# A change to a kernel

A Trainium2 kernel in raw Bass. Each change is traced through the code before it is run; then its result is given, and at the end why.

## The inputs

From the reference program:

~~~python
kernel_name = 'mk_gnn_preln_d4_gnn_r32_9e9c52'
~~~

The reference program's inputs, by name, type and shape:

~~~text
x: float32 [3125, 32]
src: int32 [103125]
dst: int32 [103125]
edge_attr_2: float32 [103125, 2]
edge_attr_3: float32 [103125, 3]
L0_gnn_w: float32 [4, 32, 32]
L0_gnn_fc_w: float32 [1, 64]
L0_gnn_fc_b: float32 [1]
L0_gnn_bias: float32 [32]
L1_gnn_W1_l: float32 [32, 64]
L1_gnn_b1: float32 [64]
L1_gnn_W1_r: float32 [32, 64]
L1_gnn_W2_l: float32 [64, 32]
L1_gnn_b2: float32 [32]
L1_gnn_W2_r: float32 [64, 32]
L2_gnn_g: float32 [32, 96]
L2_gnn_mu: float32 [3, 2]
L2_gnn_sigma: float32 [3, 2]
L2_gnn_root: float32 [32, 32]
L2_gnn_bias: float32 [32]
L3_gnn_stn1_w: float32 [125, 1, 64]
L3_gnn_stn1_b: float32 [64]
L3_gnn_stn2_w: float32 [125, 64, 64]
L3_gnn_stn2_b: float32 [64]
L3_gnn_stn3_w: float32 [64, 64]
L3_gnn_stn3_b: float32 [64]
L3_gnn_stn4_w: float32 [64, 3]
L3_gnn_stn4_b: float32 [3]
L3_gnn_conv_w: float32 [125, 32, 32]
L3_gnn_conv_b: float32 [32]
~~~

## The kernel

This version passes the check below. Parts that the changes do not touch are left out, as marked.

~~~python
from contextlib import ExitStack
import concourse.bass as bass
from concourse import mybir
F32 = mybir.dt.float32
I32 = mybir.dt.int32
BF16 = mybir.dt.bfloat16
ALU = mybir.AluOpType
ACT = mybir.ActivationFunctionType
AX = mybir.AxisListType
P = 128
N = 3125
E = 103125
NB = -(-N // P)
NP = NB * P
NH = NB + 1
HB = 13
STEPS = E // (HB * P) + 1
# ... lines 18 to 22 left out
GROUP = 16
HI = NB * 8
WIDE = NP // 4
# ... lines 26 to 35 left out
        self.per_tile = P // chunk
        self.tiles = self.blocks * block_tiles
# ... lines 38 to 43 left out
class Chain:
    def __init__(self, eng, sem):
        self.eng, self.sem, self.n = eng, sem, 0
    def step(self, ins):
        ins.then_inc(self.sem, 1)
        self.n += 1
        self.eng.wait_ge(self.sem, self.n)
    def put(self, ins):
        ins.then_inc(self.sem, 1)
        self.n += 1
# ... lines 54 to 74 left out
    at, done = whole * width, (whole * P + full * HB) * width
    sp.dma_start(tile[0:full, at:at + HB * width], flat[whole * P * width:done].rearrange("(p f) -> p f", p=full)).then_inc(loaded, 16)
    sp.dma_start(tile[full:full + 1, at:at + left * width], flat[done:E * width].rearrange("(p f) -> p f", p=1)).then_inc(loaded, 16)
def stage_setup(nc, g, ins):
    R = g.R
    with ExitStack() as c:
        sb = lambda name, shape, dt: c.enter_context(nc.sbuf_tensor(name, shape, dt))
        sem = lambda name: new_sem(nc, c, name)
        iota_i = sb("su_iota_i", [P, P], I32)
# ... lines 84 to 100 left out
        with nc.Block() as block:
            @block.gpsimd
            def _(pool):
                nc.gpsimd.iota(iota_i[:], [[1, P]], base=0, channel_multiplier=0).then_inc(iotas, 1)
# ... lines 105 to 112 left out
            def _(dve):
# ... lines 114 to 122 left out
                nc.vector.tensor_copy(g.iota_row[:], iota_i[:])
                ch.step(nc.vector.tensor_copy(g.pidx[:], pidx_i[:]))
                nc.vector.tensor_copy(g.digits[:], iota_i[:].unsqueeze(2).to_broadcast([P, P, HB]))
                nc.vector.tensor_scalar(g.minus_pidx[:], g.pidx[:], -1.0, None, ALU.mult)
                ch.step(nc.vector.tensor_copy(node_f[:], node_i[:]))
                nc.vector.tensor_scalar(g.valid[:], node_f[:, 0:NB], float(N), None, ALU.is_lt)
                nc.vector.tensor_copy(g.node_id[:], node_f[:, 0:NB])
                nc.vector.tensor_scalar(pg_i[:], pidx_i[:], R.shift, None, ALU.logical_shift_right)
                ch.step(nc.vector.tensor_scalar(cg_i[:], iota_i[:], R.shift, None, ALU.logical_shift_right))
                nc.vector.tensor_copy(g.sixteenth[:], pg_i[:])
# ... lines 133 to 136 left out
                nc.vector.tensor_scalar(R.mask[:], g.iota_row[:, 0:R.per_tile], g.sixteenth[:], None, ALU.is_equal)
                nc.vector.tensor_copy(g.ident_bf[:], g.ident[:])
                nc.vector.tensor_scalar(R.mask_t[:], cg_f[0:R.per_tile, :], g.pidx[0:R.per_tile, :], None, ALU.is_equal)
# ... lines 140 to 159 left out
def one_hot(nc, g, to, digit):
    shape = [P, to.shape[1], HB]
    return nc.vector.tensor_tensor(to[:], g.digits[:, 0:shape[1], :], digit.unsqueeze(1).to_broadcast(shape), ALU.is_equal)
def stage_histogram(nc, g):
    keys = ("src",)
    k, two = g.R.key, range(2)
    with ExitStack() as c:
        sb = lambda name, shape, dt: c.enter_context(nc.sbuf_tensor(name, shape, dt))
# ... lines 168 to 170 left out
        lo1 = [sb(f"hi_lo1_{i}", [P, P, HB], BF16) for i in two]
        hi1 = [sb(f"hi_hi1_{i}", [P, NH, HB], BF16) for i in two]
        count = c.enter_context(nc.psum_tensor("hi_count", [P, NH], F32))
        stored, steps, split = sem("hi_stored"), sem("hi_steps"), sem("hi_split")
        onehots, counted = sem("hi_onehots"), sem("hi_counted")
        with nc.Block() as block:
# ... lines 177 to 184 left out
            def _(dve):
# ... lines 186 to 193 left out
                def half(step, slot):
                    cols = bass.ds(step * HB, HB)
                    one_hot(nc, g, lo1[slot], g.lo[k][:, cols])
                    one_hot(nc, g, hi1[slot], g.hi[k][:, cols]).then_inc(onehots, 1)
# ... lines 198 to 206 left out
            def _(pe):
                nc.tensor.matmul(count[:], g.zero_bf[:], g.zero_bf[:, 0:NH], start=True, stop=False)
                with pe.Fori(0, STEPS // 2) as i:
                    for slot in two:
                        pe.wait_ge(onehots, i * 2 + (slot + 1))
                        for j in range(HB):
                            last = nc.tensor.matmul(count[:], lo1[slot][:, :, j], hi1[slot][:, :, j], start=False, stop=False)
                        last.then_inc(counted, 1)
                nc.tensor.matmul(count[:], g.zero_bf[:], g.zero_bf[:, 0:NH], start=False, stop=True).then_inc(counted, 1)
def stage_starts(nc, g, o):
    with ExitStack() as c:
        sb = lambda name, shape, dt: c.enter_context(nc.sbuf_tensor(f"{name}_{o.name}", shape, dt))
# ... lines 219 to 225 left out
        ps_in = c.enter_context(nc.psum_tensor(f"st_ps_in_{o.name}", [P, NB], F32))
        ps_tot = c.enter_context(nc.psum_tensor(f"st_ps_tot_{o.name}", [P, NB], F32))
        steps, needed, summed = sem("st_steps"), sem("st_needed"), sem("st_summed")
        with nc.Block() as block:
            @block.vector
            def _(dve):
# ... lines 232 to 235 left out
                ch.step(nc.vector.scalar_tensor_tensor(o.inv_degree[:], deg, 1.0, o.inv_degree[:], ALU.min, ALU.mult))
                ch.step(nc.vector.tensor_scalar(tmp_i[:], deg, float(o.chunk - 1), None, ALU.add))
                ch.step(nc.vector.tensor_scalar(tmp_i[:], tmp_i[:], o.shift, None, ALU.logical_shift_right))
                ch.step(nc.vector.tensor_copy(need[:], tmp_i[:]))
                ch.step(nc.vector.scalar_tensor_tensor(need[:], need[:], 0.0, g.valid[:], ALU.max, ALU.mult))
# ... lines 241 to 243 left out
                ch.step(nc.vector.tensor_tensor_scan(upto[:], g.ones[:, 0:NB], total[:], 0.0, ALU.mult, ALU.add))
# ... lines 245 to 247 left out
                ch.step(nc.vector.tensor_scalar(o.slot0[:, 0:NB], start[:], float(o.chunk), None, ALU.mult))
                ch.step(nc.vector.tensor_add(marked[:], start[:], need[:]))
                ch.step(nc.vector.tensor_scalar(marked[:], marked[:], -1.0, 0.0, ALU.add, ALU.max))
                ch.step(nc.vector.tensor_copy(o.last[:], marked[:]))
                ch.step(nc.vector.tensor_scalar(marked[:], need[:], 1.0, -PAD_START, ALU.min, ALU.mult))
                ch.step(nc.vector.tensor_scalar(marked[:], marked[:], PAD_START, None, ALU.add))
# ... lines 254 to 265 left out
def stage_sort(nc, g, o):
    W = o.words
    A = W - 1
    with ExitStack() as c:
        sb = lambda name, shape, dt: c.enter_context(nc.sbuf_tensor(f"so_{o.name}_{name}", shape, dt))
        ps = lambda name, shape: c.enter_context(nc.psum_tensor(f"so_{o.name}_{name}", shape, F32))
        sem = lambda name: new_sem(nc, c, f"so_{o.name}_{name}")
        two = range(2)
        row = [sb(f"row{i}", [P, P * HB], I32) for i in two]
# ... lines 275 to 277 left out
        lo1 = [sb(f"lo1{i}", [P, P, HB], BF16) for i in two]
        hi1 = [sb(f"hi1{i}", [P, NH, HB], BF16) for i in two]
        same = sb("same", [P, HB, P], BF16)
        rank = [sb(f"rank{i}", [P, HB], F32) for i in two]
        counts = sb("counts", [P, NH, HB + 1], F32)
# ... lines 283 to 286 left out
        part_i = sb("part_i", [P, HB], I32)
# ... lines 288 to 294 left out
        looks_read, placed, taken = sem("looks_read"), sem("placed"), sem("taken")
# ... lines 296 to 301 left out
        with nc.Block() as block:
# ... lines 303 to 322 left out
            def _(dve):
                ch = Chain(dve, steps)
                def digits(step, b, turn, first):
                    cols = bass.ds(step * HB, HB)
                    dve.wait_ge(row_in[b], turn * 16 + 16)
                    one_hot(nc, g, lo1[b], g.lo[o.key][:, cols])
                    one_hot(nc, g, hi1[b], g.hi[o.key][:, cols]).then_inc(onehots, 1)
                    keys = row[b][:].rearrange("p (e j) -> p e j", j=HB)
                    for j in range(HB):
                        last = nc.vector.scalar_tensor_tensor(same[:, j, :], keys[:, :, j], g.key_f[o.key][:, bass.ds(step * HB + j, 1)],
                                                              g.before[:], ALU.is_equal, ALU.mult, accum_out=rank[b][:, j:j + 1])
# ... lines 334 to 336 left out
                    nc.vector.tensor_copy(counts[:, :, 0], before)
                    ch.step(nc.vector.tensor_copy(counts[:, :, 1:HB + 1], ps_hist[b][:].rearrange("p j k -> p k j")))
                    flat = lambda t: t[:].rearrange("p k j -> p (k j)")
                    nc.vector.tensor_tensor_scan(flat(table[b]), flat(g.later), flat(counts), 0.0, ALU.mult, ALU.add).then_inc(tables, 1)
                    dve.wait_ge(tables, step + 1)
                def places(step, b, turn, first):
                    cols = bass.ds(step * HB, HB)
# ... lines 344 to 346 left out
                    ch.step(nc.vector.tensor_reduce(slot[:], pick[:], AX.X, ALU.add))
                    ch.step(nc.vector.tensor_add(slot_i[:], slot[:], rank[b][:]))
                    nc.vector.tensor_scalar(part_i[:], slot_i[:], P - 1, None, ALU.bitwise_and)
# ... lines 350 to 352 left out
                    nc.vector.scalar_tensor_tensor(place[b][:], part_i[:], float(o.tiles), tile_i[:], ALU.mult, ALU.add)
                    nc.vector.tensor_copy(rec[b][:, :, 0], g.key_i[o.other][:, cols])
                    nc.vector.tensor_copy(rec[b][:, :, 1:W].bitcast(F32),
                                          g.attr[o.attr][:, bass.ds(step * (HB * A), HB * A)].rearrange("p (j a) -> p j a", a=A)).then_inc(placed, 1)
                digits(0, 0, 0, True)
                digits(1, 1, 0, False)
                places(0, 0, 0, True)
                ch.restart()
                digits(2, 0, 1, False)
                places(1, 1, 0, True)
                with dve.Fori(1, half - 1) as i:
                    ch.restart()
                    for b in two:
                        digits(i * 2 + (b + 1), 1 - b, i + b, False)
                        places(i * 2 + b, b, i, False)
                ch.restart()
                digits(STEPS - 1, 1, half - 1, False)
# ... lines 370 to 372 left out
            def _(pe):
                def histograms(step, b):
                    pe.wait_ge(onehots, step + 1)
                    for j in range(HB):
                        last = nc.tensor.matmul(ps_hist[b][:, j, :], lo1[b][:, :, j], hi1[b][:, :, j], start=True, stop=True)
# ... lines 378 to 412 left out
            def _(pool):
                mark_first_chunks(pool, g, o, marked)
                bound = pool.to_reg(o.slots - 1)
                with pool.Fori(0, half) as i:
                    for b in two:
                        pool.wait_ge(placed, i * 2 + (b + 1))
                        pool.sem_inc(taken, 1)
# ... lines 420 to 432 left out
def stage_spread(nc, g, name, rows, width, marks, to, scattered=None, by_word=False):
    o = g.R
    per = o.chunks // P
    with ExitStack() as c:
        sb = lambda nm, shape: c.enter_context(nc.sbuf_tensor(f"{name}_{nm}", shape, F32))
        ps = lambda nm, shape: c.enter_context(nc.psum_tensor(f"{name}_{nm}", shape, F32))
# ... lines 439 to 446 left out
        goes_on_t, held_t, before = sb("goes_on_t", [width, P]), sb("held_t", [width, P + 1]), sb("before", [P, width])
# ... lines 448 to 453 left out
        with nc.Block() as block:
# ... lines 455 to 467 left out
            def _(dve):
                ch = Chain(dve, steps)
                dve.wait_ge(loaded, 32)
                ch.put(nc.vector.memset(held_t[:, 0:1], 0.0))
                ch.step(nc.vector.tensor_reduce(whole[:], keep[:], AX.X, ALU.min))
                ch.put(nc.vector.tensor_copy(goes_on[:], whole[:].to_broadcast([P, width])))
                for k in range(width):
                    ch.put(nc.vector.tensor_tensor_scan(spread[:, :, k], keep[:], marked[:, :, k], 0.0, ALU.mult, ALU.add))
# ... lines 476 to 479 left out
                nc.vector.tensor_tensor_scan(held_t[:, 1:P + 1], goes_on_t[:], ps_ends[:], 0.0, ALU.mult, ALU.add).then_inc(held, 1)
                dve.wait_ge(back, 1)
                ch.step(nc.vector.tensor_copy(before[:], ps_before[:]))
                for k in range(width):
                    nc.vector.tensor_tensor_scan(spread[:, :, k], keep[:], marked[:, :, k], before[:, k:k + 1],
                                                 ALU.mult, ALU.add).then_inc(spreads, 1)
# ... lines 486 to 492 left out
def collect_rows(pool, o, sums, to, got, blocks=range(NB)):
# ... lines 494 to 497 left out
def stage_collect(nc, g, name, o, sums, to, ahead=None):
# ... lines 499 to 507 left out
def stage_dense(nc, g, name, src, k, width, dst, weight_parts, collect=None):
    per = P // k
# ... lines 510 to 512 left out
    RING = 3
    blocks = lambda q: min(per, NB - q * per)
    with ExitStack() as c:
        sb = lambda nm, shape, dt=F32: c.enter_context(nc.sbuf_tensor(f"{name}_{nm}", shape, dt))
        sem = lambda nm: new_sem(nc, c, f"{name}_{nm}")
        wide = sb("wide", [per * k, per * width])
        cols = sb("cols", [per * k, groups, P])
        ps_t = [c.enter_context(nc.psum_tensor(f"{name}_ps_t{i}", [per * k, wave, P], F32)) for i in range(RING)]
        ps_o = [c.enter_context(nc.psum_tensor(f"{name}_ps_o{i}", [P, wave, per * width], F32)) for i in range(RING)]
        zeroed, loaded, turned, copied, done, taken = (
            sem(n) for n in ("zeroed", "loaded", "turned", "copied", "done", "taken"))
        with nc.Block() as block:
# ... lines 525 to 538 left out
            def _(dve):
                nc.vector.memset(wide[:], 0.0).then_inc(zeroed, 1)
                flat = dst[:].rearrange("p b w -> p (b w)")
                for n, qs in enumerate(waves):
# ... lines 543 to 551 left out
                    last.then_inc(taken, 1)
            @block.tensor
            def _(pe):
# ... lines 555 to 562 left out
                def products(n):
                    pe.wait_ge(copied, n + 1)
                    if n >= RING:
                        pe.wait_ge(taken, n - RING + 1)
                    for at, q in enumerate(waves[n]):
                        m = blocks(q)
                        last = nc.tensor.matmul(ps_o[n % RING][:, at, 0:m * width], cols[0:m * k, q, :], wide[0:m * k, 0:m * width],
# ... lines 570 to 579 left out
            def _(act):
                for n, qs in enumerate(waves):
                    act.wait_ge(turned, n + 1)
                    full = [q for q in qs if blocks(q) == per]
                    if full:
                        last = nc.scalar.copy(cols[:, full[0]:full[-1] + 1, :], ps_t[n % RING][:, 0:len(full), :])
                    if len(full) < len(qs):
                        words = blocks(qs[-1]) * k
                        last = nc.scalar.copy(cols[0:words, qs[-1], :], ps_t[n % RING][0:words, len(full), :])
                    last.then_inc(copied, 1)
def layernorm(ch, nc, g, t, out, act):
    b3 = lambda ap: ap.unsqueeze(2).to_broadcast([P, NB, F])
    ch.step(nc.vector.tensor_reduce(t.mean[:], g.x[:], AX.X, ALU.add))
    ch.step(nc.vector.tensor_scalar(t.mean[:], t.mean[:], 1.0 / F, None, ALU.mult))
    ch.step(nc.vector.tensor_sub(t.centred[:], g.x[:], b3(t.mean[:])))
    ch.step(nc.vector.tensor_mul(t.square[:], t.centred[:], t.centred[:]))
    ch.step(nc.vector.tensor_reduce(t.var[:], t.square[:], AX.X, ALU.add))
    ch.step(nc.vector.tensor_scalar(t.var[:], t.var[:], 1.0 / F, EPS_LN, ALU.mult, ALU.add))
# ... lines 598 to 602 left out
class NormBuffers:
    def __init__(self, nc, c, name):
        sb = lambda nm, shape: c.enter_context(nc.sbuf_tensor(f"{name}_{nm}", shape, F32))
# ... lines 606 to 609 left out
def stage_attention_inputs(nc, g, ins):
    with ExitStack() as c:
        sb = lambda name, shape, dt=F32: c.enter_context(nc.sbuf_tensor(name, shape, dt))
# ... lines 613 to 618 left out
        with nc.Block() as block:
# ... lines 620 to 632 left out
            def _(dve):
                ch = Chain(dve, steps)
                dve.wait_ge(loaded, 80)
                for half in range(2):
                    ch.step(nc.vector.tensor_mul(prod[:], w[:], fc[:, half * F:(half + 1) * F].unsqueeze(1).to_broadcast([F, 4, F])))
                    ch.step(nc.vector.tensor_reduce(g.att_w[:, half * 4:half * 4 + 4], prod[:], AX.X, ALU.add))
def stage_attention_tables(nc, g, ins):
    with ExitStack() as c:
        sb = lambda name, shape, dt=F32: c.enter_context(nc.sbuf_tensor(name, shape, dt))
        sem = lambda name: new_sem(nc, c, name)
        row = sb("a1_row", [P, NB, FAR])
        off = sb("a1_off", [P, NB])
        steps, made, stored = sem("a1_steps"), sem("a1_made"), sem("a1_stored")
        with nc.Block() as block:
# ... lines 647 to 652 left out
            def _(dve):
# ... lines 654 to 657 left out
                ch.step(nc.vector.tensor_scalar(off[:], g.valid[:], BIG, -BIG, ALU.mult, ALU.add))
                ch.step(nc.vector.tensor_add(row[:, :, F + 1:F + 5], g.att[:, :, 4:8], off[:].unsqueeze(2).to_broadcast([P, NB, 4])))
                dve.sem_inc(made, 1)
def stage_attention_spline(nc, g, weights, sums64):
    o = g.R
    C8, S, V = o.per_tile, o.chunk, o.vb
    W, parts = 4 * (F + 1), V // P
    with ExitStack() as c:
        sb = lambda name, shape, dt=F32: c.enter_context(nc.sbuf_tensor(f"at_{name}", shape, dt))
        sem = lambda name: new_sem(nc, c, f"at_{name}")
        two = range(2)
# ... lines 669 to 678 left out
        sums = sb("sums", [F + 1, 4, TB, C8])
# ... lines 680 to 682 left out
        both = sb("both", [F + 1, 4, 2, V])
        factor, decay = both[:, :, 0, :], both[:, :, 1, :]
        run = [sb(f"run{b}", [F + 1, 4, V]) for b in two]
        rows = [sb(f"rows{b}", [P, parts, W]) for b in two]
        bank = [c.enter_context(nc.psum_tensor(f"at_bank{k}", [P, 512], F32)) for k in range(8)]
# ... lines 688 to 698 left out
        steps, taken, terms = sem("steps"), sem("taken"), sem("terms")
# ... lines 700 to 708 left out
        with nc.Block() as block:
            @block.sync
            def _(sp):
# ... lines 712 to 724 left out
                def factors(n, b, turn):
                    cols = bass.ds(n * V, V)
# ... lines 727 to 729 left out
                    sp.dma_start(keep[b][:], o.keep[cols].rearrange("(a v) -> a v", a=1).to_broadcast([4, V])).then_inc(line_in[b], 16)
                    sp.wait_ge(made, n + 1)
                    sp.dma_start(g.factor[:, :, cols], pair[b][:]).then_inc(factors_out[b], 16)
                    sp.wait_ge(factors_out[b], turn * 16 + 16)
                    sp.dma_start(both[:], g.factor[:, :, cols].unsqueeze(0).to_broadcast([F + 1, 4, 2, V])).then_inc(factors_in, 16)
# ... lines 735 to 743 left out
            def _(pool):
                def gather(i, b, reused=True):
# ... lines 746 to 749 left out
                    pool.sem_inc(taken, 1)
# ... lines 751 to 808 left out
            def _(dve):
                dve.sem_inc(shifts, 1)
                ch = Chain(dve, steps)
                def join(n, b, first):
# ... lines 813 to 818 left out
                    for h in range(4):
                        ch.put(nc.vector.tensor_tensor_scan(run[b][:, h, :], decay[:, h, :],
                                                            sums[:, h, :, :].rearrange("f t c -> f (t c)"),
                                                            run[1 - b][:, h, V - 1:V], ALU.mult, ALU.add))
                    ch.wait()
                    dve.sem_inc(scanned, 1)
                def factors(n, b, turn):
                    dve.wait_ge(line_in[b], turn * 32 + 32)
                    ch.step(nc.vector.tensor_scalar(fade[b], keep[b][:], 1.0e38, -1.0e38, ALU.mult, ALU.add))
                    ch.step(nc.vector.tensor_tensor_scan(upto[b][:], fade[b], line[b], upto[1 - b][:, V - 1:V], ALU.add, ALU.max))
                    nc.vector.tensor_sub(line[b], line[b], upto[b][:]).then_inc(differences, 1)
                    ch.put(nc.vector.tensor_sub(fade[b][:, 0:1], upto[1 - b][:, V - 1:V], upto[b][:, 0:1]))
# ... lines 831 to 834 left out
                ch.put(nc.vector.memset(run[1][:], 0.0))
                ch.step(nc.vector.memset(upto[1][:], 0.0))
                sl.begin_vector(dve, ch)
                def one(n, b, turn, first=False, second=False):
# ... lines 839 to 841 left out
                    ch.step(nc.vector.scalar_tensor_tensor(leaky[:], score[:], 0.2, score[:], ALU.mult, ALU.max))
# ... lines 843 to 869 left out
            def _(act):
# ... lines 871 to 877 left out
                def store_rows(n, b, turn):
                    act.wait_ge(rows_turned, n + 2)
                    act.wait_ge(rows_out[b], turn * 16 + 16)
                    nc.scalar.copy(rows[b][:], ps_rows).then_inc(rows_copied, 1)
                    act.wait_ge(rows_copied, n + 2)
                    act.dma_start(g.att_sums[bass.ds(n * V, V), :].rearrange("(q p) w -> p q w", p=P), rows[b][:]).then_inc(rows_out[b], 16)
                def one(n, b, turn, first=False):
                    act.wait_ge(far_in[b], turn * (16 * TB) + 16 * TB)
                    act.wait_ge(turned, n + 1)
                    nc.scalar.copy(term[:], far[b][:, :, F + 1:F + 5]).then_inc(terms, 1)
# ... lines 888 to 894 left out
                    for k in two:
                        half = slice(k * (TB // 2), (k + 1) * (TB // 2))
                        last = nc.scalar.copy(sums[:, :, half, :].rearrange("f h t c -> f t h c"), ps_sum[k])
# ... lines 898 to 919 left out
def stage_attention_mean(nc, g, got, normed):
    with ExitStack() as c:
        weight = c.enter_context(nc.sbuf_tensor("am_weight", [P, NB, 4], F32))
        steps = new_sem(nc, c, "am_steps")
        with nc.Block() as block:
            @block.vector
            def _(dve):
# ... lines 927 to 930 left out
                ch.step(nc.vector.scalar_tensor_tensor(weight[:], g.degree[g.R.key][:, 0:NB].unsqueeze(2).to_broadcast([P, NB, 4]), 1.0,
                                                       weight[:], ALU.min, ALU.mult))
                ch.step(nc.vector.tensor_mul(normed[:].rearrange("p b (h f) -> p b h f", f=F), v[:, :, :, 0:F],
                                             weight[:].unsqueeze(3).to_broadcast([P, NB, 4, F])))
class Spline:
    def __init__(self, nc, c, g, name, fin, fout, sums, near=None, shared=None):
        o = g.R
        self.nc, self.g, self.o, self.fin, self.fout, self.sums = nc, g, o, fin, fout, sums
        self.near, self.shared = near, shared
        self.C8, self.V = o.per_tile, o.vb
# ... lines 941 to 953 left out
        sb = lambda nm, shape, dt=F32: c.enter_context(nc.sbuf_tensor(f"{name}_{nm}", shape, dt))
# ... lines 955 to 976 left out
        self.rows = sb("rows", [P, self.parts, fout])
# ... lines 978 to 985 left out
    def banks(self, c, name):
        ps = lambda nm, shape: c.enter_context(self.nc.psum_tensor(f"{name}_{nm}", shape, F32))
# ... lines 988 to 1003 left out
    def begin_vector(self, dve, ch):
        nc = self.nc
        ends = 3.0e38
        for k, (lo, hi) in enumerate(((ends, 0.0), (-ends, 0.0), (0.0, 0.0), (0.0, -ends), (0.0, ends))):
            nc.vector.memset(self.lows[:, k:k + 1], float(k - 1))
            nc.vector.memset(self.highs[:, k:k + 1], float(k + 1))
# ... lines 1010 to 1022 left out
    def points(self, dve, ch, m, b, turn, first=False):
# ... lines 1024 to 1026 left out
        if self.near is not None:
# ... lines 1028 to 1033 left out
            ch.step(nc.vector.tensor_scalar(self.pos[:], self.pos[:], 4.0, None, ALU.mult))
        else:
            ch.step(nc.vector.tensor_scalar(self.pos[:], pseudo, 4.0, None, ALU.mult))
# ... lines 1037 to 1042 left out
        ch.put(nc.vector.tensor_sub(up[:], x, wide(self.lows[:])))
        ch.step(nc.vector.tensor_sub(down[:], wide(self.highs[:]), x))
        ch.put(nc.vector.tensor_tensor(up[:], up[:], wide(self.floor[:]), ALU.max))
# ... lines 1046 to 1051 left out
        for k in range(2):
            if k == 1 or not first:
                dve.wait_ge(self.products, m * TB + (1 - (1 - k) * self.HT))
            ts = slice(k * self.HT, (k + 1) * self.HT)
# ... lines 1056 to 1063 left out
        if self.fin == 1:
            ch.step(nc.vector.tensor_scalar(far[:, :, 0], self.rec[b][:, :, 0], float(N), None, ALU.is_lt))
# ... lines 1066 to 1075 left out
    def scan(self, dve, ch, m):
# ... lines 1077 to 1080 left out
        nc.vector.tensor_tensor_scan(self.run[:], self.keep[:], self.ps_out[:], self.carry[:], ALU.mult, ALU.add).then_inc(self.scanned, 1)
# ... lines 1082 to 1093 left out
    def outer_products(self, pe, m, third=None):
        ring = len(self.ps_outer)
        for t in range(TB):
# ... lines 1097 to 1105 left out
            for r in range(self.RG):
                part = slice(r * self.KR, (r + 1) * self.KR)
# ... lines 1108 to 1144 left out
    def copy_products(self, act, m):
        act.wait_ge(self.made, m + 1)
        if self.fin == 1:
            act.wait_ge(self.products, m * TB + (TB + 1))
            for k, bank in enumerate(self.ps_outer):
                cols = slice(k * self.bank * self.C8, (k * self.bank + bank.shape[1]) * self.C8)
                last = self.nc.scalar.copy(self.outer[:, :, cols].rearrange("k f (t c) -> k t f c", c=self.C8), bank[:])
            last.then_inc(self.outers, 1)
            return
        for q in range(TB // self.BT):
            act.wait_ge(self.products, m * TB + (q * self.BT + self.BT + 1))
            cols = slice(q * self.BT * self.C8, (q + 1) * self.BT * self.C8)
            to = self.outer[:, :, cols].rearrange("k f (t r c) -> k t f r c", r=self.RG, c=self.CR)
            for r in range(self.RG):
                self.nc.scalar.copy(to[:, :, :, r, :], self.ps_outer[q % len(self.ps_outer)][r][:]).then_inc(self.outers, 1)
    def store_rows(self, act, m):
        act.wait_ge(self.turned, m + 2)
        act.wait_ge(self.out, m * 16 + 16)
        self.nc.scalar.copy(self.rows[:], self.ps_by_chunk[:]).then_inc(self.copied, 1)
# ... lines 1164 to 1169 left out
def stage_spline_gathered(nc, g, name, weights, fin, fout, sums, table, near):
    with ExitStack() as c:
        sl = Spline(nc, c, g, name, fin, fout, sums, near=near)
        sl.banks(c, name)
        steps, taken = new_sem(nc, c, f"{name}_steps"), new_sem(nc, c, f"{name}_taken")
# ... lines 1175 to 1177 left out
        with nc.Block() as block:
# ... lines 1179 to 1191 left out
            def _(pool):
                def gather(i, b):
                    pool.wait_ge(sl.loaded[b], i * sl.loads + sl.loads)
                    pool.sem_inc(taken, 1)
# ... lines 1196 to 1232 left out
                def step(n, nxt, turn):
                    sl.outer_products(pe, n)
                    if nxt is not None:
                        sl.near_shifts(pe, n + 1, nxt, turn)
                    sl.through_weights(pe, n)
                    sl.turn(pe, n)
# ... lines 1239 to 1251 left out
def stage_spline_ones(nc, g, name, weights, fin, fout, sums, scattered):
    with ExitStack() as c:
# ... lines 1254 to 1256 left out
        o, two = g.R, range(2)
        first, rest = range(min(2, sl.XS)), range(2, sl.XS)
        with nc.Block() as block:
# ... lines 1260 to 1277 left out
            def _(dve):
# ... lines 1279 to 1285 left out
                nc.vector.tensor_scalar(g.near[:, :, 0:4], g.att[:, :, 0:4], g.fc_b[:], None, ALU.add).then_inc(near_made, 1)
# ... lines 1287 to 1309 left out
            def _(act):
                sl.begin_scalar(act)
                sl.copy_products(act, 0)
                with act.Fori(1, o.blocks) as n:
                    sl.copy_products(act, n)
                    sl.store_rows(act, n - 1)
                sl.store_rows(act, o.blocks - 1)
                sl.end_scalar(act)
def stage_adjacency(nc, g, collect):
    o = g.R
    groups = o.tiles // GROUP
# ... lines 1321 to 1326 stand in the diff
        sem = lambda name: new_sem(nc, c, f"ad_{name}")
        two = range(2)
        rec = sb("rec", [P, o.tiles, o.words], I32)
# ... lines 1330 to 1342 stand in the diff
        out_low, out_high = sem("out_low"), sem("out_high")
        stored = [sem(f"stored{b}") for b in two]
        collected = rows_sem(nc, "ad_collected")
        with nc.Block() as block:
            @block.gpsimd
            def _(pool):
                nc.gpsimd.iota(iota_i[:], [[1, HI]], base=0, channel_multiplier=0).then_inc(iotas, 1)
                collect_rows(pool, *collect, collected)
            @block.sync
            def _(sp):
                sp.dma_start(rec[:].rearrange("p t w -> p (t w)"), o.rec.rearrange("(p t) w -> p (t w)", p=P)).then_inc(loaded, 16)
                sp.dma_start(node_f[:], g.near_chunk[4].rearrange("(g c) -> c g", c=P),
                             allow_slow_non_contiguous=True).then_inc(nodes_in, 16)
                for h in range(4):
                    sp.dma_start(g.near_rows.rearrange("(t h) c -> h t c", h=4)[h], g.near_chunk[h].rearrange("(t c) -> t c", c=o.per_tile)).then_inc(near_out, 16)
                for b in two:
                    sp.sem_inc(stored[b], 16)
                with sp.Fori(0, groups // 2) as i:
                    for b in two:
                        n = i * 2 + b
                        sp.wait_ge(out_low, n + 1)
                        sp.wait_ge(out_high, n + 1)
                        sp.dma_start(g.adjacent[bass.ds(n * P, P), :], by_chunk[b][:].rearrange("p k l -> p (k l)")).then_inc(stored[b], 16)
                for b in two:
                    sp.wait_ge(stored[b], 16 * (groups // 2) + 16)
                sp.wait_ge(near_out, 64)
            @block.vector
            def _(dve):
# ... lines 1371 to 1382 stand in the diff
                    nc.vector.tensor_tensor(lo1[b][:], digits[:], lo[:, cols].unsqueeze(1).to_broadcast(shape), ALU.is_equal)
                    for j in range(GROUP):
                        last = nc.vector.tensor_scalar(cell1[b][:, j, :], cells[:], cell[:, bass.ds(n * GROUP + j, 1)], None, ALU.is_equal)
                    last.then_inc(onehots, 1)
                def evacuate(n, b, turn):
                    dve.wait_ge(turned, n * 2 + 1)
                    dve.wait_ge(stored[b], turn * 16 + 16)
                    nc.vector.tensor_copy(by_chunk[b][:, 0:cut, :], ps_half[0][:, 0:cut, :]).then_inc(out_low, 1)
                for b in two:
                    one_hots(b, b)
                with dve.Fori(0, groups // 2 - 1) as i:
                    for b in two:
                        n = i * 2 + b
                        dve.wait_ge(counted, n * sets + sets)
                        one_hots(n + 2, b)
                        evacuate(n, b, i)
                for b in two:
                    evacuate(groups - 2 + b, b, groups // 2 - 1)
                dve.wait_ge(nodes_in, 16)
                nc.vector.tensor_copy(g.chunk_node[:], node_f[:])
            @block.tensor
            def _(pe):
                def products(n, b, first=False):
                    pe.wait_ge(onehots, n + 1)
# ... lines 1407 to 1415 stand in the diff
                        if h == 0:
                            pe.wait_ge(taken, n * sets + sets)
                        if not first:
                            pe.wait_ge(out, n)
                        for k in range(at, to):
                            last = nc.tensor.transpose(ps_half[h][:, k - at, :], counts[b][:, k, :], g.ident_bf[:])
                        last.then_inc(turned, 1)
                products(0, 0, first=True)
                products(1, 1)
                transposes(0, 0, first=True)
                with pe.Fori(0, groups // 2 - 1) as i:
                    for b in two:
                        products(i * 2 + (b + 2), b)
                        transposes(i * 2 + (b + 1), 1 - b)
                transposes(groups - 1, 1)
            @block.scalar
            def _(act):
                def copy_sets(n, b, first=False):
                    if not first:
                        act.wait_ge(turned, n * 2 - 2)
# ... lines 1436 to 1443 stand in the diff
                    nc.scalar.copy(by_chunk[b][:, cut:NB, :], ps_half[1][:, 0:NB - cut, :]).then_inc(out_high, 1)
                copy_sets(0, 0, first=True)
                copy_sets(1, 1, first=True)
                evacuate(0, 0, 0)
                with act.Fori(0, groups // 2 - 1) as i:
                    for b in two:
                        copy_sets(i * 2 + (b + 2), b)
                        evacuate(i * 2 + (b + 1), 1 - b, i + b)
                evacuate(groups - 1, 1, groups // 2 - 1)
class HeldCounts:
    def __init__(self, nc, c, g, name, groups):
        self.g, self.groups = g, list(groups)
        self.tile = c.enter_context(nc.sbuf_tensor(f"{name}_counts", [P, len(self.groups), NP], BF16))
# ... lines 1457 to 1460 left out
def stage_neighbours(nc, g, name, table, to, beside=None, degree=None, held=(), collect=None, scatter=None):
    o = g.R
    groups = o.tiles // GROUP
    RING = 4
    others = [n for n in range(groups) if not any(n in h.groups for h in held)]
    W, BANK = 3 * F + 1, 512
# ... lines 1467 to 1470 left out
    with ExitStack() as c:
        sb = lambda nm, shape, dt=F32: c.enter_context(nc.sbuf_tensor(f"{name}_{nm}", shape, dt))
# ... lines 1473 to 1475 left out
        rows = work[:, 0:groups * F].rearrange("p (n f) -> p n f", f=F)
        rest = work[:, groups * F:(groups + most) * F].rearrange("p (n f) -> p n f", f=F)
        sums = work[0:W, :]
        parts = sb("parts", [P, groups, W + 1], BF16)
        counts = [sb(f"counts{b}", [P, NP], BF16) for b in range(RING)]
        fold = sb("fold", [W, F + 1])
        ps_sum = [c.enter_context(nc.psum_tensor(f"{name}_ps_sum{k}", [P, BANK], F32)) for k in range(banks)]
        ps_fold = c.enter_context(nc.psum_tensor(f"{name}_ps_fold", [P, BANK], F32))
# ... lines 1484 to 1489 left out
        with nc.Block() as block:
# ... lines 1491 to 1501 left out
            def _(sp):
                if extra:
                    extra.load(sp)
                for m, n in enumerate(others):
                    if m >= RING:
                        sp.wait_ge(used, m - RING + 1)
                    sp.dma_start(counts[m % RING][:], g.adjacent[n * P:(n + 1) * P, :]).then_inc(counts_in[m % RING], 16)
            @block.vector
            def _(dve):
# ... lines 1511 to 1513 left out
                ch.put(nc.vector.memset(parts[:, :, 3 * F:], 1.0))
                ch.step(nc.vector.memset(fold[:], 0.0))
                for k in range(3):
                    ch.put(nc.vector.tensor_copy(fold[k * F:(k + 1) * F, 0:F], g.ident[k * F:(k + 1) * F, k * F:(k + 1) * F]))
# ... lines 1518 to 1530 left out
                for k in range(1, banks, 2):
                    cols = slice(k * BANK, min((k + 1) * BANK, NP))
                    dve.wait_ge(done, k + 1)
                    nc.vector.tensor_copy(sums[:, cols], ps_sum[k][0:W, 0:cols.stop - cols.start]).then_inc(copied_d, 1)
                for k, (at, end) in enumerate(((0, per_fold), (per_fold, NB))):
                    of = (ps_fold, ps_sum[0])[k][:, 0:(end - at) * (F + 1)].rearrange("p (b w) -> p b w", w=F + 1)
                    dve.wait_ge(folded, k + 1)
                    ch.put(nc.vector.tensor_copy(to[:, at:end, :], of[:, :, 0:F]))
                    if degree is not None:
                        ch.put(nc.vector.tensor_copy(degree[:, at:end], of[:, :, F]))
                ch.wait()
                if degree is not None:
# ... lines 1543 to 1545 left out
                    ch.step(nc.vector.scalar_tensor_tensor(inv[:], degree[:], 1.0, inv[:], ALU.min, ALU.mult))
            @block.tensor
            def _(pe):
                wave = 0
                for n in range(groups):
# ... lines 1551 to 1553 left out
                    if n in others:
                        m = others.index(n)
                        pe.wait_ge(counts_in[m % RING], 16 * (m // RING) + 16)
                        of = counts[m % RING]
# ... lines 1558 to 1562 left out
                    for k in range(banks):
                        cols = slice(k * BANK, min((k + 1) * BANK, NP))
                        last = nc.tensor.matmul(ps_sum[k][0:W, 0:cols.stop - cols.start], parts[:, n, 0:W], of[:, cols],
# ... lines 1566 to 1581 left out
            def _(act):
                if extra:
                    extra.scalar(act)
                for k in range(0, banks, 2):
                    cols = slice(k * BANK, min((k + 1) * BANK, NP))
                    act.wait_ge(done, k + 1)
                    nc.scalar.copy(sums[:, cols], ps_sum[k][0:W, 0:cols.stop - cols.start]).then_inc(copied_a, 1)
class EdgeWeights:
    def __init__(self, nc, c, g, ins):
        self.nc, self.g, self.ins = nc, g, ins
        self.mu_in, self.sigma_in = ins["L2_gnn_mu"], ins["L2_gnn_sigma"]
        sb = lambda nm, shape, dt=F32: c.enter_context(nc.sbuf_tensor(f"ew_{nm}", shape, dt))
        sem = lambda nm: new_sem(nc, c, f"ew_{nm}")
        self.mu, self.scale, self.diff = sb("mu", [P, 3, 2]), sb("scale", [P, 3, 2]), sb("diff", [P, STEPS * HB, 2])
        self.part_i, self.part_f = self.diff[:, :, 0].bitcast(I32), self.diff[:, :, 1]
# ... lines 1597 to 1602 left out
        last = (STEPS - 1) * HB
# ... lines 1604 to 1614 left out
    def vector(self, dve, ch):
        nc, g, scale, diff, b3 = self.nc, self.g, self.scale, self.diff, [P, STEPS * HB, 2]
        dve.wait_ge(self.edges_in, 48 * len(self.edges))
        ch.put(nc.vector.tensor_scalar(g.edge_src[:], self.src[:], float(N), None, ALU.min))
        ch.step(nc.vector.tensor_scalar(self.part_i, self.dst[:], 2, None, ALU.logical_shift_right))
        ch.step(nc.vector.tensor_copy(g.edge_row[:], self.part_i))
        ch.step(nc.vector.tensor_scalar(self.part_i, self.dst[:], 3, None, ALU.bitwise_and))
        ch.step(nc.vector.tensor_copy(self.part_f, self.part_i))
        for k in range(4):
            ch.put(nc.vector.tensor_scalar(g.edge_of4[:, :, k], self.part_f, float(k), None, ALU.is_equal))
        dve.wait_ge(self.loaded, 32)
        ch.step(nc.vector.tensor_mul(scale[:], scale[:], scale[:]))
        ch.step(nc.vector.tensor_scalar(scale[:], scale[:], 1e-15, None, ALU.add))
# ... lines 1628 to 1640 left out
def stage_messages(nc, g, name, table, to):
    half, two = STEPS // 2, range(2)
    COLS = WIDE // 2
    chunks = -(-WIDE // P)
    with ExitStack() as c:
        sb = lambda nm, shape, dt=F32: c.enter_context(nc.sbuf_tensor(f"{name}_{nm}", shape, dt))
        ps = lambda nm, shape: c.enter_context(nc.psum_tensor(f"{name}_{nm}", shape, F32))
        sem = lambda nm: new_sem(nc, c, f"{name}_{nm}")
        iota_i, iota = sb("iota_i", [P, WIDE], I32), sb("iota", [P, WIDE])
# ... lines 1650 to 1655 left out
        sums, turned_rows = sb("sums", [P, WIDE]), sb("turned_rows", [P, chunks, P])
# ... lines 1657 to 1659 left out
        iotas, steps, indexed, mixes, ready, summed, all_in, copied, turned, out, stored, taken = (
            sem(n) for n in ("iotas", "steps", "indexed", "mixes", "ready", "summed", "all_in", "copied", "turned", "out", "stored", "taken"))
        with nc.Block() as block:
            @block.gpsimd
            def _(pool):
                nc.gpsimd.iota(iota_i[:], [[1, WIDE]], base=0, channel_multiplier=0).then_inc(iotas, 1)
                with pool.Fori(0, half) as i:
                    for b in two:
                        pool.wait_ge(indexed, i * 2 + (b + 1))
                        pool.sem_inc(taken, 1)
# ... lines 1670 to 1673 left out
            def _(dve):
# ... lines 1675 to 1677 left out
                def one_hots(step, b):
                    for j in range(HB):
                        last = nc.vector.tensor_scalar(row1[b][:, j, :], iota[:], g.edge_row[:, bass.ds(step * HB + j, 1)], None, ALU.is_equal)
                    ch.put(last)
                def mix(step, b, turn):
                    cols = bass.ds(step * HB, HB)
                    dve.wait_ge(gathered[b], turn * (16 * HB) + 16 * HB)
                    rows3 = got[b][:].rearrange("p t (k f) -> p t k f", k=3)
                    ch.step(nc.vector.tensor_mul(rows3, rows3, g.edge_gauss[:, cols, :].unsqueeze(3).to_broadcast([P, HB, 3, F])))
# ... lines 1687 to 1689 left out
                    nc.vector.tensor_mul(of4[b][:], mixed[:].unsqueeze(2).to_broadcast(b4),
                                         g.edge_of4[:, cols, :].unsqueeze(3).to_broadcast(b4)).then_inc(ready, 1)
                for b in two:
                    index_of(b, b)
                ch.put(nc.vector.memset(zero[:], 0.0))
                dve.wait_ge(iotas, 1)
                ch.step(nc.vector.tensor_copy(iota[:], iota_i[:]))
# ... lines 1697 to 1718 left out
                ch.put(nc.vector.tensor_copy(turned_rows[:, 4:full, :], ps_turn[1][:, 0:full - 4, :]))
# ... lines 1720 to 1722 left out
            def _(pe):
# ... lines 1724 to 1737 left out
                for q in range(chunks):
                    cols = min(P, WIDE - q * P)
                    last = nc.tensor.transpose(ps_turn[q // 4][0:cols, q % 4, :], sums[:, q * P:q * P + cols], g.ident[:])
# ... lines 1741 to 1743 left out
            def _(act):
                for k in two:
                    act.wait_ge(all_in, k + 1)
                    nc.scalar.copy(sums[:, k * COLS:(k + 1) * COLS], ps_sum[k][:]).then_inc(copied, 1)
# ... lines 1748 to 1759 left out
def stage_nodes(nc, g, name, rows, work, stores=(), collect=None, ahead=None):
# ... lines 1761 to 1795 left out
def layers(nc, g, ins, out):
    bc = lambda ap, width: ap.unsqueeze(1).to_broadcast([P, NB, width])
    per_node = lambda ap, width: ap.unsqueeze(2).to_broadcast([P, NB, width])
    def elu(ch, act, to, tmp):
        ch.step(nc.vector.tensor_scalar(tmp, to, 0.0, None, ALU.min))
        act(tmp, ACT.Exp)
        ch.step(nc.vector.tensor_scalar(tmp, tmp, -1.0, None, ALU.add))
        ch.step(nc.vector.scalar_tensor_tensor(to, to, 0.0, tmp, ALU.max, ALU.add))
    def scope():
        c = ExitStack()
        return c, (lambda name, shape: c.enter_context(nc.sbuf_tensor(name, shape, F32)))
# ... lines 1807 to 1809 left out
    c, sb = scope()
# ... lines 1811 to 1828 left out
    with c0:
        g.into = sb0("into", [P, NB, F])
        c, sb = scope()
        with c:
            g.edge_src = c.enter_context(nc.sbuf_tensor("edge_src", [P, STEPS * HB], I32))
# ... lines 1834 to 1837 left out
            held = HeldCounts(nc, c1, g, "held", range(g.R.tiles // GROUP)[4::5][:14])
            c2, sb2 = scope()
            with c2:
# ... lines 1841 to 1844 left out
                def work(ch, rows, act, t):
                    ch.step(nc.vector.scalar_tensor_tensor(g.x[:], mean[:], 0.25, g.x[:], ALU.mult, ALU.add))
# ... lines 1847 to 1897 left out
        c, sb = scope()
# ... lines 1899 to 1927 left out
def build(nc, ins, out):
    g = Shared()
    g.R = Order("r", 16, 4, 37, TB)
    with ExitStack() as c:
        dram = lambda name, shape, dt=F32: nc.dram_tensor(name, shape, dt, kind="Internal").ap()
        sb = lambda name, shape, dt=F32: c.enter_context(nc.sbuf_tensor(name, shape, dt))
        g.pad_lo = {"src": dram("pad_lo_src", [EP], BF16)}
        g.pad = {"src": dram("pad_src", [EP], I32)}
        for o, key, other, attr in ((g.R, "src", "dst", "edge_attr_3"),):
# ... lines 1937 to 1940 left out
            o.mask = sb(f"mask_{o.name}", [P, o.per_tile])
# ... lines 1942 to 1945 left out
        V = g.R.chunks
        g.att_table, g.near_chunk = dram("att_table", [NP, FAR]), dram("near_chunk", [5, V])
        tall = 4 * g.R.tiles
        g.near_rows, g.top = dram("near_rows", [tall, g.R.per_tile]), dram("top", [tall, g.R.per_tile])
# ... lines 1950 to 1958 left out
        g.R.mask_t = sb("mask_t", [g.R.per_tile, P])
        g.iota_row, g.pidx, g.minus_pidx = sb("iota_row", [P, P]), sb("pidx", [P, 1]), sb("minus_pidx", [P, 1])
        g.ident, g.below, g.before = sb("ident", [P, P]), sb("below", [P, P]), sb("before", [P, P])
# ... lines 1962 to 1964 left out
        g.node_id, g.sixteenth = sb("node_id", [P, NB]), sb("sixteenth", [P, 1])
        g.ident_bf = sb("ident_bf", [P, P], BF16)
        g.chunk_node = sb("chunk_node", [P, g.R.tiles // GROUP], I32)
# ... lines 1968 to 1972 left out
        with ExitStack() as cs:
            sbs = lambda name, shape, dt=F32: cs.enter_context(nc.sbuf_tensor(name, shape, dt))
            cols = STEPS * HB
            g.key_f = {"src": sbs("key_f_src", [P, cols])}
            g.lo, g.hi = {"src": sbs("lo_src", [P, cols], BF16)}, {"src": sbs("hi_src", [P, cols], BF16)}
            g.attr = {"edge_attr_3": sbs("attr_3", [P, cols * 3])}
            g.key_i = {k: sbs(f"key_i_{k}", [P, cols], I32) for k in ("src", "dst")}
            g.later = sbs("later", [P, NH, HB + 1])
            g.digits = sbs("digits", [P, P, HB], BF16)
# ... lines 1982 to 2009 left out
~~~

## The check

Each version is built for the chip and then run in the instruction-level simulator with its race detector on. The run must end, and the outputs must be finite and agree with the reference within bounds. A version can fail by a data race, a semaphore race, a deadlock, NaN or inf, wrong values, a read of memory that it has not written, or a refusal by the build. The simulator fills memory that was never written with NaN and refuses most reads of bytes that still belong to an earlier tile.

## Change 1, to the kernel above

~~~diff
--- before.py
+++ after.py
@@ -1321,6 +1321,8 @@
     assert groups % 2 == 0 and o.per_tile * GROUP == P
     SET = 4
     sets = GROUP // SET
+    HALF, CH = 2, o.per_tile // 2
+    cells_of = NB * CH
     cut = 16
     with ExitStack() as c:
         sb = lambda name, shape, dt: c.enter_context(nc.sbuf_tensor(f"ad_{name}", shape, dt))
@@ -1330,13 +1332,14 @@
         part_i = sb("part_i", [P, o.tiles], I32)
         lo, cell = sb("lo", [P, o.tiles], BF16), sb("cell", [P, o.tiles], F32)
         iota_i = sb("iota_i", [P, HI], I32)
-        digits, cells = sb("digits", [P, P, GROUP], BF16), sb("cells", [P, HI], BF16)
+        digits, cells = sb("digits", [P, P, GROUP], BF16), sb("cells", [P, cells_of], BF16)
         node_f = sb("node_f", [P, groups], F32)
+        upper, quarter = sb("upper", [P, 1], F32), sb("quarter", [P, 1], F32)
         lo1 = [sb(f"lo1{b}", [P, P, GROUP], BF16) for b in two]
-        cell1 = [sb(f"cell1{b}", [P, GROUP, HI], BF16) for b in two]
+        cell1 = [sb(f"cell1{b}", [P, GROUP, cells_of], BF16) for b in two]
         counts = [sb(f"counts{b}", [P, NB, P], BF16) for b in two]
         by_chunk = [sb(f"by_chunk{b}", [P, NB, P], BF16) for b in two]
-        ps_set = [c.enter_context(nc.psum_tensor(f"ad_ps_set{k}", [P, SET, 256], F32)) for k in two]
+        ps_set = [c.enter_context(nc.psum_tensor(f"ad_ps_set{k}", [P, HALF, SET, P], F32)) for k in two]
         ps_half = [c.enter_context(nc.psum_tensor(f"ad_ps_half{k}", [P, 16, P], BF16)) for k in two]
         loaded, iotas, steps, nodes_in, near_out = sem("loaded"), sem("iotas"), sem("steps"), sem("nodes_in"), sem("near_out")
         onehots, counted, taken, turned = sem("onehots"), sem("counted"), sem("taken"), sem("turned")
@@ -1371,12 +1374,14 @@
                 ch = Chain(dve, steps)
                 dve.wait_ge(iotas, 1)
                 ch.put(nc.vector.tensor_copy(digits[:], iota_i[:, 0:P].unsqueeze(2).to_broadcast([P, P, GROUP])))
-                ch.put(nc.vector.tensor_copy(cells[:], iota_i[:]))
+                ch.put(nc.vector.tensor_copy(cells[:], iota_i[:, 0:cells_of]))
+                ch.step(nc.vector.tensor_scalar(upper[:], g.sixteenth[:], float(CH), float(CH), ALU.is_ge, ALU.mult))
+                ch.put(nc.vector.tensor_sub(quarter[:], g.sixteenth[:], upper[:]))
                 dve.wait_ge(loaded, 16)
                 ch.step(nc.vector.tensor_scalar(part_i[:], rec[:, :, 0], P - 1, None, ALU.bitwise_and))
                 ch.step(nc.vector.tensor_copy(lo[:], part_i[:]))
                 ch.step(nc.vector.tensor_scalar(part_i[:], rec[:, :, 0], 7, None, ALU.logical_shift_right))
-                ch.step(nc.vector.tensor_scalar(cell[:], part_i[:], float(o.per_tile), g.sixteenth[:], ALU.mult, ALU.add))
+                ch.step(nc.vector.tensor_scalar(cell[:], part_i[:], float(CH), quarter[:], ALU.mult, ALU.add))
                 def one_hots(n, b):
                     cols = bass.ds(n * GROUP, GROUP)
                     shape = [P, P, GROUP]
@@ -1407,9 +1412,12 @@
                     for k in range(sets):
                         if not (first and k < 2):
                             pe.wait_ge(taken, n * sets + (k - 1))
-                        for j in range(SET):
-                            last = nc.tensor.matmul(ps_set[k % 2][:, j, 0:HI], lo1[b][:, :, k * SET + j], cell1[b][:, k * SET + j, :],
-                                                    start=True, stop=True)
+                        for m in range(SET * HALF):
+                            r = m % HALF
+                            j = m // HALF
+                            rows = slice(r * (P // HALF), (r + 1) * (P // HALF))
+                            last = nc.tensor.matmul(ps_set[k % 2][:, r, j, 0:cells_of], lo1[b][rows, :, k * SET + j],
+                                                    cell1[b][rows, k * SET + j, :], start=True, stop=True)
                         last.then_inc(counted, 1)
                 def transposes(n, b, first=False):
                     for h, (at, to, out) in enumerate(((0, cut, out_low), (cut, NB, out_high))):
@@ -1436,8 +1444,8 @@
                     for k in range(sets):
                         act.wait_ge(counted, n * sets + (k + 1))
                         cols = slice(k * SET * o.per_tile, (k + 1) * SET * o.per_tile)
-                        nc.scalar.copy(counts[b][:, :, cols].rearrange("p k (j c) -> p j k c", c=o.per_tile),
-                                       ps_set[k % 2][:, :, 0:HI].rearrange("p j (k c) -> p j k c", c=o.per_tile)).then_inc(taken, 1)
+                        nc.scalar.copy(counts[b][:, :, cols].rearrange("p k (j r c) -> p r j k c", r=HALF, c=CH),
+                                       ps_set[k % 2][:, :, :, 0:cells_of].rearrange("p r j (k c) -> p r j k c", c=CH)).then_inc(taken, 1)
                 def evacuate(n, b, turn):
                     act.wait_ge(turned, n * 2 + 2)
                     act.wait_ge(stored[b], turn * 16 + 16)
~~~

### Trace

1. The diff, hunk by hunk.
- Hunk 1 adds `HALF = 2`, `CH = o.per_tile // 2`, `cells_of = NB * CH`.
- Hunk 2 shrinks `cells` and `cell1` from `HI` to `cells_of` columns, adds `upper` and `quarter` ([P, 1] fp32), and reshapes `ps_set` from [P, SET, 256] to [P, HALF, SET, P] fp32.
- Hunk 3 (VectorE) copies `iota_i[:, 0:cells_of]` into `cells`, writes `upper` and `quarter`, and builds `cell` from `CH` and `quarter`; two more increments land on `steps`.
- Hunk 4 (TensorE) replaces 4 matmuls over 128 partitions by 8 over 64 partitions, writing `ps_set[k % 2][:, r, j, 0:cells_of]`; `counted` still gets one increment per set.
- Hunk 5 (ScalarE) changes both access patterns of the copy from `ps_set` into `counts[b]`; `taken` still gets one increment per set.

2. Constants. `NB = 25`, `HI = 200`. The assert `o.per_tile * GROUP == P` with `GROUP = 16` gives `per_tile = 8`, so `CH = 4`, `cells_of = 100`, `sets = 4`. `g.sixteenth` is copied from `pg_i = pidx_i >> R.shift`; `Order("r", 16, 4, 37, TB)` suggests shift 4, hence values 0..7, which the old formula `block * 8 + sixteenth < 200` also needs. Lines 133 to 136 are left out.

3. Does the smaller cell index still place each count? `upper = (sixteenth >= 4) * 4`, `quarter = sixteenth - upper`. Partition 0: sixteenth 0, quarter 0, r = 0. Partition 63: 3, quarter 3, r = 0. Partition 64: 4, upper 4, quarter 0, r = 1. Partition 127: 7, quarter 3, r = 1. Rows 0..63 are r = 0 and rows 64..127 are r = 1, so the old index is r * 4 + quarter. The new cell is block * 4 + quarter, at most 24 * 4 + 3 = 99. A block of 25 or more gives 100 or more and matches no column, as it gave 200 or more before. `cells` holds 0..99, exact in bf16. The arithmetic is equivalent.

4. Are the new VectorE instructions ordered? `upper` goes through `ch.step`, which waits for all increments so far, before `tensor_sub` reads it. `quarter` is a `ch.put`; the next step, `ch.step(... bitwise_and)`, waits for a count that includes that put, three instructions before `quarter[:]` is read as a pointer scalar. `g.sixteenth` was written in `stage_setup` and was already read in this block. Both inputs of `tensor_sub` start at partition 0, and all of these operands are fp32 in SBUF. Closed by the step after `dve.wait_ge(loaded, 16)`.

5. Which banks do the matmuls write? `ps_set[k]` is 2 × 4 × 128 × 4 = 4096 bytes per partition, the same as 4 × 256 × 4 before. The offset of `[r, j]` is r × 2048 + j × 512 bytes, with 400 bytes written. Trips: m = 0 is (r 0, j 0) at 0; m = 1 is (r 1, j 0) at 2048; m = 4 is (r 0, j 2) at 1024; m = 7 is (r 1, j 3) at 3584..3984. The Trainium skill, "PSUM — Partial Sum Buffer", warns that two row tiles must not write one bank at the same time. Here row tile 0 writes only the first bank of the tensor and row tile 64 only the second, given a bank-aligned start; the old layout, with 1024-byte slices that must not cross a bank, and the four tensors of 4096 bytes filling all 8 banks, force that alignment: `ps_half` is 16 × 128 × 2 = 4096 bytes twice, total 16384. No bank sees two row tiles. Across sets, k and k + 1 use different tensors.

6. Written-bits and operands. Every matmul has `start=True, stop=True`, so nothing accumulates and a cleared bank loses only bits, not data. `lo1[b][rows, :, k * SET + j]` is [64, 128] and `cell1[b][rows, ..., :]` is [64, 100], both bf16, both starting at partition 0 or both at 64. The Trainium skill, "TensorE: Matmul & The Clock Gate", allows row positions 0/32/64/96 matching the operands' start partitions. The output is [128, 100] from PSUM partition 0, inside one bank. Legal.

7. Does one increment of `counted` cover all eight matmuls? `last` is m = 7. The page cited in step 6 states that matmuls start and end in program order even across row groups, and that a single increment on the last is sound. Counts by hand: n = 0, k = 0 raises `counted` to 1 and ScalarE waits for `0 * 4 + 1`; n = 0, k = 2 waits `taken >= 1`, the copy of set 0 out of `ps_set[0]`; n = 1, k = 0 waits `taken >= 3`, the copy of (0, 2), again `ps_set[0]`; the last set waits for `n * 4 + 2`, the copy two sets back. One copy now reads both banks of its tensor, as before, and increments once. The semaphore arithmetic is unchanged and closes.

8. Is every byte the copy reads written? It reads `[:, r, j, 0:100]` for both r and all four j; step 5 writes exactly those. Columns 100..127 of each slice are never read. Destination column within `cols` is j × 8 + r × 4 + c, equal to the old j × 8 + sixteenth. All 32 columns of all 25 blocks are written. Closed.

9. How many dimensions do the new copy patterns have? Before: `p j k c`, partition plus three free dims (4, 25, 8). After: `p r j k c`, partition plus four free dims (2, 4, 25, 4). Can they be merged? Source steps in fp32 elements: r 512, j 128, k 4, c 1; r and j merge (4 × 128 = 512), and k and c merge (4 × 1 = 4), leaving two dims. Destination steps in `counts[b]` ([P, 25, 128]): r 4, j 8, k 128, c 1. In the order r, j, k, c: k with c needs step 4 but has 128; j with k needs 3200 but has 8; r with j needs 32 but has 4. No neighbours merge, so the ScalarE output needs four free dims.

10. Does an activation copy accept four free dims? The Trainium skill, "SBUF — State Buffer", mentions a 4-D tensor layout of step and count pairs but does not say which instructions carry it. The kernel's own code points to three for ScalarE. In `copy_products` the view `"k f (t r c) -> k t f r c"` has four free dims, and the code loops `for r in range(self.RG)` and copies `to[:, :, :, r, :]`, three at a time. The attention copy uses `"f h t c -> f t h c"`, again three. No printed `nc.scalar.copy` exceeds three free dims. The new copy is the first with a five-dim pattern that cannot be folded, and the split over r that `copy_products` makes is absent here.

11. Weighing. Values, banks, written-bits, semaphores and first reads all close (steps 3 to 8); SBUF use shrinks. The open point is the four-free-dim output of the ScalarE copy. The limit is not stated outright, but the kernel's handling of the same shape elsewhere suggests it, and an operand that does not fit the instruction would be met at build time, before any run. If the pattern is accepted, the version should pass, with the alternating row-tile matmuls as the riskiest access, closed by `r` selecting the bank in `ps_set[k % 2][:, r, j, 0:cells_of]`. The forecast is a refusal by the build at the copy into `counts[b]`.

Verdict before the run: the build refuses it (chance of passing: 30 in 100).

### Result

The version passed the check. It also gave the right result on a Trainium2 chip.

## Why change 1 passed

A near version failed with a data race:

~~~text
PsumBankConflict: PSUM bank conflict (core 0): PE WRITE(ad_ps_set0) and the earlier PE WRITE(ad_ps_set0) both use PSUM bank 1, partitions 0-31, and nothing orders them: the earlier instruction is PE instruction #3886 and engine PE is only synchronized with PE instructions through #3882. PSUM collision: two Tensor Engine matmuls from different row tiles (stationary operands at SBUF partitions 64 and 0, tiling mode 64x128) write the same PSUM bank quadrant (partitions 0-127 and 0-127) without ordering. The PE array runs different row tiles of one tiling mode concurrently; on trn2 this is NRT error 1004 (PSUM_COLLISION) at 4 or more fp32 columns per matmul and silently wrong sums at 1-2 columns [cut]
~~~

From that version to this one:

~~~diff
--- before.py
+++ after.py
@@ -1340,5 +1340,5 @@
         counts = [sb(f"counts{b}", [P, NB, P], BF16) for b in two]
         by_chunk = [sb(f"by_chunk{b}", [P, NB, P], BF16) for b in two]
-        ps_set = [c.enter_context(nc.psum_tensor(f"ad_ps_set{k}", [P, SET * HALF, P], F32)) for k in two]
+        ps_set = [c.enter_context(nc.psum_tensor(f"ad_ps_set{k}", [P, HALF, SET, P], F32)) for k in two]
         ps_half = [c.enter_context(nc.psum_tensor(f"ad_ps_half{k}", [P, 16, P], BF16)) for k in two]
         loaded, iotas, steps, nodes_in, near_out = sem("loaded"), sem("iotas"), sem("steps"), sem("nodes_in"), sem("near_out")
@@ -1415,7 +1415,7 @@
                         for m in range(SET * HALF):
                             r = m % HALF
-                            j = (m // HALF + r * (SET // 2)) % SET
+                            j = m // HALF
                             rows = slice(r * (P // HALF), (r + 1) * (P // HALF))
-                            last = nc.tensor.matmul(ps_set[k % 2][:, j * HALF + r, 0:cells_of], lo1[b][rows, :, k * SET + j],
+                            last = nc.tensor.matmul(ps_set[k % 2][:, r, j, 0:cells_of], lo1[b][rows, :, k * SET + j],
                                                     cell1[b][rows, k * SET + j, :], start=True, stop=True)
                         last.then_inc(counted, 1)
@@ -1445,6 +1445,6 @@
                         act.wait_ge(counted, n * sets + (k + 1))
                         cols = slice(k * SET * o.per_tile, (k + 1) * SET * o.per_tile)
-                        nc.scalar.copy(counts[b][:, :, cols].rearrange("p k (j c) -> p j k c", c=CH),
-                                       ps_set[k % 2][:, :, 0:cells_of].rearrange("p j (k c) -> p j k c", c=CH)).then_inc(taken, 1)
+                        nc.scalar.copy(counts[b][:, :, cols].rearrange("p k (j r c) -> p r j k c", r=HALF, c=CH),
+                                       ps_set[k % 2][:, :, :, 0:cells_of].rearrange("p r j (k c) -> p r j k c", c=CH)).then_inc(taken, 1)
                 def evacuate(n, b, turn):
                     act.wait_ge(turned, n * 2 + 2)
~~~

The riskiest new access is the loop `for m in range(SET * HALF)`, which alternates matmuls between SBUF partitions 0..63 and 64..127. The deciding rule is the one cited in step 5, and the message repeats it: different row tiles of one tiling mode must not write one bank quadrant unordered. The shape `[P, HALF, SET, P]` with output `[:, r, j, 0:cells_of]` puts each slice at r × 2048 + j × 512 bytes, so each row tile owns one bank.

The near version wrote `[:, j * HALF + r, 0:cells_of]` of `[P, SET * HALF, P]`. Its slots ran 0, 5, 2, 7, 4, 1, 6, 3, with 0..3 in the first bank and 4..7 in the second. The rotation of `j` separated the first four matmuls. Then m = 3 (r 1, slot 7) and m = 4 (r 0, slot 4) shared the second bank, with no wait inside the set. The message fits such a pair: partitions 64 then 0, bank 1. The earlier write is m = 3: PE is synchronized through #3882, so #3883 is m = 0 and #3886 is m = 3. Program order does not separate them, since row tiles run concurrently. Before the change every matmul into `ps_set` spanned 128 partitions, so no second row tile existed there.

The four-free-dim ScalarE copy was accepted by the build, and the chip run gave the right result.

The trace in hindsight. Step 10 went wrong. It asked "Does an activation copy accept four free dims?" and answered "The kernel's own code points to three for ScalarE". It assumed that the loop `for r in range(self.RG)` in `copy_products` exists because of a dimension limit. The printed line shows another reason: the source is `self.ps_outer[q % len(self.ps_outer)][r][:]`, a separate operand for each r. Its allocation is left out, but separate sources would give one copy per r without any dimension limit. The only statement at hand, the 4-D layout cited in step 10, counts steps along the partition, with partitions carried separately, and so fits four free dims. Step 11 admitted "The limit is not stated outright" and still ranked it first.

Step 7 is right on the counts, but completion order does not keep row tiles apart; step 5 does. Steps 3 to 6, 8 and 9 recount correctly.

To carry over. When a matmul is split into row tiles, compute the bank of every output slice over the whole loop and confirm that no bank quadrant receives two row tiles of one tiling mode without a wait or an explicit drain between them. Before reading a loop elsewhere in the kernel as evidence of an operand limit, check whether its operands already force that loop.
